# Semaphore bookkeeping of the adjacency-building loop: the Pool turn-column copy and the window-add counter

A Trainium2 kernel in raw Bass, reviewed for correctness before it was run.

## The reference

~~~python
import numpy as np
import jax
import jax.numpy as jnp
def _softmax(x, axis=-1):
    return jax.nn.softmax(x, axis=axis)
def _gelu(x):
    return jax.nn.gelu(x, approximate=True)
def _silu(x):
    return jax.nn.silu(x)
def _sigmoid(x):
    return jax.nn.sigmoid(x)
def _layernorm(x, axis=-1, eps=1e-05):
    m = jnp.mean(x, axis=axis, keepdims=True)
    v = jnp.var(x, axis=axis, keepdims=True)
    return (x - m) / jnp.sqrt(v + eps)
def _scatter_add(tgt, idx, src, axis=0):
    return tgt.at[idx].add(src)
def _segment_sum(src, seg, n):
    return jax.ops.segment_sum(src, seg, n)
kernel_name = 'mk_gnn_resnorm_d2_gnn_r32_5ad928'
def setup_inputs(seed: int=0):
    np.random.seed(seed)
    _w = jnp.asarray
    def _rec_inputs():
        import jax
        import jax.numpy as jnp
        _gk = jax.random.key(seed)
        x = -0.0002117 + 1 * jax.random.normal(jax.random.fold_in(_gk, 1), (3125, 256), jnp.float32)
        src = jax.random.randint(jax.random.fold_in(_gk, 2), (50000,), 0, 3125, jnp.int32)
        dst = jnp.minimum((3125 * jax.random.uniform(jax.random.fold_in(_gk, 3), (50000,)) ** 2.0).astype(jnp.int32), 99999)
        _o = jnp.argsort(dst, stable=True)
        src = src[_o]
        dst = dst[_o]
        return (x, src, dst)
    x, src, dst = _rec_inputs()
    def _L0_gnn_setup():
        import jax, jax.numpy as jnp
        import numpy as np
        N_NODES = 3125
        N_EDGES = 50000
        D = 256
        def _gcn_conv(x, src, dst, W, b, n):
            xw = x @ W
            ones = jnp.ones(dst.shape, dtype=xw.dtype)
            deg = jax.ops.segment_sum(ones, dst, num_segments=n) + 1.0
            dinv = jax.lax.rsqrt(deg)
            coef = dinv[src] * dinv[dst]
            msg = xw[src] * coef[:, None]
            agg = jax.ops.segment_sum(msg, dst, num_segments=n)
            self_loop = (dinv * dinv)[:, None] * xw
            return agg + self_loop + b
        key = jax.random.key(seed)
        ks = jax.random.split(key, 8)
        scale = 1.0 / np.sqrt(D)
        x = jax.random.normal(ks[0], (N_NODES, D), dtype=jnp.float32)
        edge_index = jax.random.randint(ks[1], (2, N_EDGES), 0, N_NODES, dtype=jnp.int64)
        W1 = jax.random.normal(ks[2], (D, D), dtype=jnp.float32) * scale
        b1 = jnp.zeros((D,), dtype=jnp.float32)
        W2 = jax.random.normal(ks[3], (D, D), dtype=jnp.float32) * scale
        b2 = jnp.zeros((D,), dtype=jnp.float32)
        W3 = jax.random.normal(ks[4], (D, D), dtype=jnp.float32) * scale
        b3 = jnp.zeros((D,), dtype=jnp.float32)
        return {'x': x, 'edge_index': edge_index, 'W1': W1, 'b1': b1, 'W2': W2, 'b2': b2, 'W3': W3, 'b3': b3}
    _L0_gnn_all = _L0_gnn_setup()
    _L0_gnn_in = {k: v for k, v in _L0_gnn_all.items() if k in ('W1', 'b1', 'W2', 'b2', 'W3', 'b3')}
    del _L0_gnn_all
    def _L1_gnn_setup():
        import jax, jax.numpy as jnp
        import numpy as np
        N = 3125
        E = 50000
        IN_FEATS = 256
        OUT_FEATS = 256
        MAXK = 32
        def _maxk(x, k):
            _, idx = jax.lax.top_k(x, k)
            rows = jnp.arange(x.shape[0])[:, None]
            mask = jnp.zeros_like(x).at[rows, idx].set(1.0)
            return x * mask
        key = jax.random.key(seed)
        k1, k2, k3, k4, k5 = jax.random.split(key, 5)
        feat = jax.random.normal(k1, (N, IN_FEATS), dtype=jnp.float32)
        W_self = jax.random.normal(k2, (IN_FEATS, OUT_FEATS), dtype=jnp.float32) * (1.0 / np.sqrt(IN_FEATS))
        W_neigh = jax.random.normal(k3, (IN_FEATS, OUT_FEATS), dtype=jnp.float32) * (1.0 / np.sqrt(IN_FEATS))
        src = jax.random.randint(k4, (E,), 0, N, dtype=jnp.int64)
        dst = jax.random.randint(k5, (E,), 0, N, dtype=jnp.int64)
        return {'feat': feat, 'W_self': W_self, 'W_neigh': W_neigh, 'src': src, 'dst': dst}
    _L1_gnn_all = _L1_gnn_setup()
    _L1_gnn_in = {k: v for k, v in _L1_gnn_all.items() if k in ('W_self', 'W_neigh')}
    del _L1_gnn_all
    return {'x': x, 'src': src, 'dst': dst, 'L0_gnn_W1': _L0_gnn_in['W1'], 'L0_gnn_b1': _L0_gnn_in['b1'], 'L0_gnn_W2': _L0_gnn_in['W2'], 'L0_gnn_b2': _L0_gnn_in['b2'], 'L0_gnn_W3': _L0_gnn_in['W3'], 'L0_gnn_b3': _L0_gnn_in['b3'], 'L1_gnn_W_self': _L1_gnn_in['W_self'], 'L1_gnn_W_neigh': _L1_gnn_in['W_neigh']}
def reference(x, src, dst, L0_gnn_W1, L0_gnn_b1, L0_gnn_W2, L0_gnn_b2, L0_gnn_W3, L0_gnn_b3, L1_gnn_W_self, L1_gnn_W_neigh):
    import jax
    import jax.numpy as jnp
    def _L0_gnn_ref(x, edge_index, W1, b1, W2, b2, W3, b3):
        import jax, jax.numpy as jnp
        import numpy as np
        N_NODES = 3125
        N_EDGES = 50000
        D = 256
        def _gcn_conv(x, src, dst, W, b, n):
            xw = x @ W
            ones = jnp.ones(dst.shape, dtype=xw.dtype)
            deg = jax.ops.segment_sum(ones, dst, num_segments=n) + 1.0
            dinv = jax.lax.rsqrt(deg)
            coef = dinv[src] * dinv[dst]
            msg = xw[src] * coef[:, None]
            agg = jax.ops.segment_sum(msg, dst, num_segments=n)
            self_loop = (dinv * dinv)[:, None] * xw
            return agg + self_loop + b
        src, dst = (edge_index[0], edge_index[1])
        n = x.shape[0]
        h = jax.nn.relu(_gcn_conv(x, src, dst, W1, b1, n))
        h = jax.nn.relu(_gcn_conv(h, src, dst, W2, b2, n))
        return _gcn_conv(h, src, dst, W3, b3, n)
    def _L1_gnn_ref(feat, W_self, W_neigh, src, dst):
        import jax, jax.numpy as jnp
        import numpy as np
        N = 3125
        E = 50000
        IN_FEATS = 256
        OUT_FEATS = 256
        MAXK = 32
        def _maxk(x, k):
            _, idx = jax.lax.top_k(x, k)
            rows = jnp.arange(x.shape[0])[:, None]
            mask = jnp.zeros_like(x).at[rows, idx].set(1.0)
            return x * mask
        n = feat.shape[0]
        h_self = feat @ W_self
        h_neigh = feat @ W_neigh
        h_sparse = _maxk(h_neigh, MAXK)
        msg = h_sparse[src]
        summed = jax.ops.segment_sum(msg, dst, num_segments=n)
        deg = jax.ops.segment_sum(jnp.ones((src.shape[0],), dtype=feat.dtype), dst, num_segments=n)
        neigh = summed / jnp.maximum(deg, 1.0)[:, None]
        return h_self + neigh
    edge_index = jnp.stack([src, dst])
    x = _layernorm(x + _L0_gnn_ref(x, edge_index, L0_gnn_W1, L0_gnn_b1, L0_gnn_W2, L0_gnn_b2, L0_gnn_W3, L0_gnn_b3), axis=-1)
    x = _layernorm(x + _L1_gnn_ref(x, L1_gnn_W_self, L1_gnn_W_neigh, src, dst), axis=-1)
    return x
_drawn_inputs = setup_inputs
def setup_inputs(seed=0):
    import zlib
    import numpy as np
    out = dict(_drawn_inputs(seed))
    spreads = {'L0_gnn_b1': (0.0, 0.1), 'L0_gnn_b2': (0.0, 0.1), 'L0_gnn_b3': (0.0, 0.1)}
    factors = {'L0_gnn_W1': 2.835}
    for name, (base, spread) in spreads.items():
        noise = np.random.default_rng([zlib.crc32(name.encode()), seed]).standard_normal(out[name].shape)
        drawn = base * np.exp(spread * noise) if base else spread * noise
        out[name] = jnp.asarray(drawn.astype(out[name].dtype))
    for name, factor in factors.items():
        out[name] = (out[name] * factor).astype(out[name].dtype)
    return out
~~~

## The kernel before

This version passed the check below.

~~~python
import numpy as np
import concourse.bass as bass
from concourse import mybir
from concourse.alu_op_type import AluOpType as ALU
F32 = mybir.dt.float32
F16 = mybir.dt.float16
I32 = mybir.dt.int32
ACT = mybir.ActivationFunctionType
N = 3125
E = 50000
D = 256
TR = 125
NT = N // TR
HB = D // 128
WIN = 20
NW = -(-N // WIN)
AC = NW * WIN
GE = 256
NG = -(-E // GE)
GK = -(-NG // 128)
GL = NG - 128 * (GK - 1)
ELAST = E - GE * (NG - 1)
NS = NW + NG - 1
AHEAD = 3
RING = AHEAD + 1
NSP = NS + RING
UNROLL = 8
assert NS % UNROLL == 0 and E % 128 < 256 and GK == 2
NOWHERE = 40000
ROUND = 1.5 * 2 ** 23
CT = 4
CW = CT * TR
NC = 1 + (NT - 1) // CT
TOPK = 32
GONE = -3.0e38
def chunk(i):
    if isinstance(i, int) and i < 2:
        return (1, CT) if i == 0 else (0, 1)
    return CT * i - (CT - 1), CT
def first_of(i):
    if isinstance(i, int) and i < 2:
        return CT * i
    return CT * i - (CT - 1)
def gnn(nc, x, src, dst, w1, b1, w2, b2, w3, b3, wself, wneigh, out):
    def sb(name, shape, dt):
        return nc.alloc_sbuf_tensor(name, shape, dt).ap()
    def sem(name):
        return nc.alloc_semaphore(name)
    xparts_dram = [nc.dram_tensor(f"xparts{l}", (NT, TR, 2 * D), F16, kind="Internal").ap() for l in range(3)]
    base_dram = nc.dram_tensor("base", (NT, TR, D), F32, kind="Internal").ap()
    AT = sb("AT", [128, NT * AC], F16)
    X = sb("X", [128, NT * 2 * D], F16)
    S = sb("S", [128, 14 * D], F32)
    W = sb("W", [128, HB, 2 * D], F32)
    W3 = sb("W3", [128, HB, D], F32)
    DG = sb("DG", [128, CT * TR], F32)
    B12 = sb("B12", [128, 2, D], F32)
    B3 = sb("B3", [128, D], F32)
    ident = sb("ident", [128, 128], F32)
    ident16 = sb("ident16", [128, TR], F16)
    zero16 = sb("zero16", [128, TR], F16)
    one16 = sb("one16", [128, 1], F16)
    one32 = sb("one32", [128, 1], F32)
    tabs = sb("tabs", [128, 8, NT], F32)
    deg, dinv, sdeg, rdeg, rneigh = (tabs[0:TR, i, :] for i in range(5))
    mhalf = tabs[0:TR, 5, :]
    phalf = tabs[0:TR, 6, :]
    steps_off = sb("steps_off", [1, NS], I32)
    stats = sb("stats", [128, CT, 6], F32)
    mv = sb("mv", [128, CT, 2], F32)
    rstd = sb("rstd", [128, CT], F32)
    top8 = sb("top8", [128, TOPK // 8, 8], F32)
    ATt = AT.rearrange("p (t c) -> p t c", t=NT)
    Xt = X.rearrange("p (t a d) -> p t a d", t=NT, a=2)
    St = S.rearrange("p (k d) -> p k d", d=D)
    DGt = DG.rearrange("p (j n) -> p j n", j=CT)
    keyhot = X[:, 0:RING * 2 * 500].rearrange("p (r h n) -> p r h n", r=RING, h=2)
    o = RING * 2 * 500
    lohot = X[:, o:o + RING * 2 * 126].rearrange("p (r h n) -> p r h n", r=RING, h=2)
    o += RING * 2 * 126
    counted = X[:, o:o + RING * 500].rearrange("p (r n) -> p r n", r=RING)
    o += RING * 500
    ints = X[:, o:o + 4 * 2 * GE].bitcast(I32).rearrange("p (q k e) -> p q k e", q=2, k=2)
    o += 4 * 2 * GE
    flts = X[:, o:o + 4 * 2 * GE].bitcast(F32).rearrange("p (q k e) -> p q k e", q=2, k=2)
    o += 4 * 2 * GE
    grouphot = X[:, o:o + 2 * NS].rearrange("p (k s) -> p k s", k=2)
    o += 2 * NS
    assert o <= NT * 2 * D
    KEYS = NT * WIN
    hi = X[:, 0:1024].bitcast(F32).rearrange("p (k e) -> p k e", k=2)
    wd = X[:, 1024:2048].bitcast(F32).rearrange("p (k e) -> p k e", k=2)
    q16 = X[:, 2048:2048 + 3 * 2 * GE].rearrange("p (q k e) -> p q k e", q=3, k=2)
    gcol16 = X[:, 3584:3584 + 256].rearrange("p (k m) -> p k m", k=2)
    assert 3840 <= RING * 2 * 500
    o = 0
    steptab = S[:, o:o + 4 * NSP].rearrange("p (q h s) -> p q h s", q=2, h=2)
    o += 4 * NSP
    iota_s = S[:, o:o + NS]
    o += NS
    bstep = S[:, o:o + NS]
    o += NS
    iota_key = S[:, o:o + KEYS // 2].bitcast(F16)
    o += KEYS // 2
    iota_lo = S[:, o:o + 64].bitcast(F16)
    o += 64
    lastd = S[:, o:o + 4].bitcast(I32)
    o += 4
    gend = S[:, o:o + 2]
    o += 2
    gprev = S[:, o:o + 2]
    o += 2
    gidx = S[:, o:o + 2]
    o += 2
    turn_lo = S[:, o:o + 2 * UNROLL].rearrange("p (h u) -> p h u", h=2)
    o += 2 * UNROLL
    tmpk = S[:, o:o + NS]
    o += NS
    assert o <= 14 * D, o
    P = nc.alloc_psum_tensor("P", [128, 8, 512], F32).ap()
    s_edges = sem("edges_loaded")
    s_prev = sem("previous_dst_loaded")
    s_wts = sem("weights_loaded")
    s_pc = sem("pool_constants_ready")
    s_dc = sem("dve_constants_ready")
    s_v = sem("dve_step_done")
    s_p = sem("pool_step_done")
    s_zero = sem("at_zeroed")
    s_sel = sem("edges_selected")
    s_tab = sem("step_tables_ready")
    s_key = sem("keyhot_ready")
    s_lo = sem("lohot_ready")
    s_turn = sem("turn_columns_copied")
    s_cnt = sem("window_counted")
    s_cp = sem("counted_copied")
    s_add = sem("counted_added")
    s_diag = sem("self_loops_added")
    s_drow = sem("degree_row_summed")
    s_dcp = sem("degree_row_copied")
    s_dcol = sem("degree_columns_ready")
    s_degc = sem("degrees_copied")
    s_pow = sem("degree_powers_ready")
    s_rd = sem("degree_tables_ready")
    s_xl = [sem(f"x_loaded{i}") for i in range(2)]
    s_xh = sem("x1_high_ready")
    s_x1 = sem("x1_parts_ready")
    s_aev = sem("chunk_evacuated")
    s_dg = sem("diagonals_ready")
    s_w1 = sem("w1_applied")
    s_h = sem("hidden_ready")
    s_wx = sem("next_operand_multiplied")
    s_ph = sem("high_parts_ready")
    s_pl = sem("low_parts_ready")
    s_st = sem("parts_stored")
    s_st3 = [sem(f"last_parts_stored{i}") for i in range(2)]
    s_used = sem("operand_tiles_used")
    s_re = [sem(f"operand_reloaded{i}") for i in range(NC)]
    s_xr = [sem(f"residual_loaded{i}") for i in range(2)]
    s_xb = sem("residual_and_bias_ready")
    s_mv = sem("mean_and_variance_ready")
    s_rs = sem("rstd_ready")
    s_ln = sem("normalised")
    s_tr = sem("x1_transposed")
    s_tc = sem("x1_transpose_copied")
    s_hh = sem("self_and_neighbour_ready")
    s_hn = sem("neighbour_copied")
    s_bs = sem("base_ready")
    s_bst = [sem(f"base_stored{i}") for i in range(2)]
    s_sp = sem("sparse_ready")
    s_wn = sem("neighbour_weights_loaded")
    s_nd = sem("self_loops_removed")
    s_topk = sem("topk_step_done")
    s_out = [sem(f"out_stored{i}") for i in range(2)]
    def edge_rows(a, k):
        n = 128 if k == 0 else GL - 1
        return a[128 * k * GE:(128 * k + n) * GE].rearrange("(g e) -> g e", e=GE), n
    def parts_rows(l, t0, nt):
        return xparts_dram[l][bass.ds(t0, nt), :, :].rearrange("t p e -> p t e")
    def tile_rows(a, t0, nt):
        return a[bass.ds(t0, nt), :, :].rearrange("t p d -> p t d")
    x_t = x.rearrange("(t p) d -> t p d", p=TR)
    out_t = out.rearrange("(t p) d -> t p d", p=TR)
    parts_out = S[:, 8 * D:12 * D].bitcast(F16).rearrange("p (j a d) -> p j a d", j=CT, a=2)
    aggT = St[:, 0:4, :].rearrange("p k d -> p (k d)")[:, 0:2 * CW].rearrange("p (h n) -> p h n", h=2)
    hT = St[:, 4:8, :].rearrange("p k d -> p (k d)")[:, 0:2 * CW].rearrange("p (h n) -> p h n", h=2)
    NXG = -(-NT // 4)
    def chunks(eng, step):
        for i in range(3):
            step(i, i)
        with eng.Fori(0, (NC - 3) // 2) as turn:
            step(2 * turn + 3, 3)
            step(2 * turn + 4, 4)
    def slot2(k, j):
        return (first_of(k) + j) % 2
    def ring_slots(k, nt):
        return St[0:TR, 4 * (k % 2):4 * (k % 2) + nt, :]
    def ring_tile(k, j):
        return St[0:TR, 4 * (k % 2) + j, :]
    last_parts = [St[0:TR, 8 + r, :].bitcast(F16).rearrange("p (a d) -> p a d", a=2) for r in range(2)]
    neigh_row = St[0:TR, 10, :]
    neigh_left = St[0:TR, 11, :]
    sparse_row = St[0:TR, 12, :]
    x1T = [DG[:, r * 2 * TR:(r + 1) * 2 * TR].rearrange("p (h n) -> p h n", h=2) for r in range(2)]
    def agg_bank(li, h):
        return P[:, 2 * (li % 2) + h, :]
    with nc.Block() as block:
        @block.sync
        def _(sp):
            for q, a in ((0, src), (1, dst)):
                rows, n = edge_rows(a, 0)
                sp.dma_start(ints[0:n, q, 0, :], rows).then_inc(s_edges, 16)
            sp.wait_ge(s_dc, 1)
            for q, a in ((0, src), (1, dst)):
                rows, n = edge_rows(a, 1)
                sp.dma_start(ints[0:n, q, 1, :], rows).then_inc(s_edges, 16)
                sp.dma_start(ints[n:n + 1, q, 1, 0:ELAST],
                             a[GE * (NG - 1):E].rearrange("(g e) -> g e", g=1)).then_inc(s_edges, 16)
            last = dst[0:(NG - 1) * GE].rearrange("(g e) -> g e", e=GE)[:, GE - 1:GE]
            sp.dma_start(lastd[1:128, 0:1], last[0:127, :],
                         allow_slow_non_contiguous=True).then_inc(s_prev, 16)
            sp.dma_start(lastd[0:GL, 1:2], last[127:NG - 1, :],
                         allow_slow_non_contiguous=True).then_inc(s_prev, 16)
            for a, dest in ((w1, W[:, :, 0:D]), (w2, W[:, :, D:2 * D]), (w3, W3[:, :, :])):
                sp.dma_start(dest, a.rearrange("(h p) d -> p h d", p=128)).then_inc(s_wts, 16)
            for a, dest in ((b1, B12[:, 0, :]), (b2, B12[:, 1, :]), (b3, B3[:, :])):
                sp.dma_start(dest, a.rearrange("(o d) -> o d", o=1).broadcast_to([128, D])).then_inc(s_wts, 16)
            sp.wait_ge(s_add, NS)
            for g in range(NXG):
                nt = min(4, NT - 4 * g)
                if g >= 2:
                    sp.wait_ge(s_x1, 4 * (g - 1))
                sp.dma_start(St[0:TR, 4 * (g % 2):4 * (g % 2) + nt, :],
                             tile_rows(x_t, 4 * g, nt)).then_inc(s_xl[g % 2], 16)
            def reload(l):
                for q in range(NC):
                    t0, nt = (0, 1) if q == 0 else (4 * q - 3, CT)
                    i = {0: 1, 1: 0}.get(q, q)
                    if l < 2:
                        sp.wait_ge(s_st, 16 * (NC * l + max(i + 1, 2 if q < 2 else 0)))
                    else:
                        done = first_of(i) + nt
                        sp.wait_ge(s_st3[0], 16 * ((done + 1) // 2))
                        sp.wait_ge(s_st3[1], 16 * (done // 2))
                    sp.wait_ge(s_used, NC * NC * l + NC * (NC - 1) + q + 1)
                    sp.dma_start(Xt[0:TR, t0:t0 + nt, :, :].rearrange("p t a d -> p t (a d)"),
                                 parts_rows(l, t0, nt)).then_inc(s_re[q], 16)
            for l in range(2):
                for i in range(NC):
                    t0, nt = chunk(i)
                    sp.wait_ge(s_ph, NT * l + first_of(i) + nt)
                    sp.wait_ge(s_pl, NT * l + first_of(i) + nt)
                    sp.dma_start(parts_rows(l, t0, nt),
                                 parts_out[0:TR, 0:nt, :, :].rearrange("p j a d -> p j (a d)")).then_inc(s_st, 16)
                    if l == 0 and i == NC - 1:
                        sp.wait_ge(s_wx, NC)
                        for a, dest in ((wself, W[:, :, 0:D]), (wneigh, W[:, :, D:2 * D])):
                            sp.dma_start(dest, a.rearrange("(h p) d -> p h d", p=128)).then_inc(s_wn, 16)
                reload(l)
            def load_ring(i, rows):
                t0, nt = chunk(i)
                sp.dma_start(ring_slots(i, nt), tile_rows(rows, t0, nt)).then_inc(s_xr[i % 2], 16)
            sp.wait_ge(s_wx, 2 * NC)
            load_ring(0, x_t)
            load_ring(1, x_t)
            for i in range(NC):
                t0, nt = chunk(i)
                for j in range(nt):
                    o = first_of(i) + j
                    sp.wait_ge(s_bs, o + 1)
                    sp.dma_start(tile_rows(base_dram, t0 + j, 1), ring_slots(i, nt)[:, j:j + 1, :]
                                 ).then_inc(s_bst[i % 2], 16)
                    sp.wait_ge(s_ph, 2 * NT + o + 1)
                    sp.wait_ge(s_pl, 2 * NT + o + 1)
                    sp.dma_start(parts_rows(2, t0 + j, 1), last_parts[o % 2].rearrange("p a d -> p (a d)")
                                 .unsqueeze(1)).then_inc(s_st3[o % 2], 16)
                if i + 2 < NC:
                    sp.wait_ge(s_bst[i % 2], 16 * sum(chunk(c)[1] for c in range(i % 2, i + 1, 2)))
                    load_ring(i + 2, x_t)
            reload(2)
            for r in range(2):
                sp.wait_ge(s_bst[r], 16 * sum(chunk(c)[1] for c in range(r, NC, 2)))
            load_ring(0, base_dram)
            load_ring(1, base_dram)
            for i in range(NC):
                t0, nt = chunk(i)
                sp.wait_ge(s_ln, NT + first_of(i) + nt)
                sp.dma_start(tile_rows(out_t, t0, nt), ring_slots(i, nt)).then_inc(s_out[i % 2], 16)
                if i + 2 < NC:
                    sp.wait_ge(s_out[i % 2], 16 * (i // 2 + 1))
                    load_ring(i + 2, base_dram)
            for r in range(2):
                sp.wait_ge(s_out[r], 16 * len(range(r, NC, 2)))
        @block.gpsimd
        def _(pool):
            done = [0]
            def link(ins):
                done[0] += 1
                ins.then_inc(s_p, 1)
                pool.wait_ge(s_p, done[0])
            link(pool.memset(ident[:, :], 0.0))
            link(pool.affine_select(out=ident[:, :], in_=ident[:, :], compare_op=ALU.not_equal, fill=1.0,
                                    base=0, pattern=[[-1, 128]], channel_multiplier=1))
            link(pool.iota(iota_s, pattern=[[1, NS]], base=0, channel_multiplier=0,
                           allow_small_or_imprecise_dtypes=True))
            link(pool.iota(gidx, pattern=[[128, 2]], base=0, channel_multiplier=1,
                           allow_small_or_imprecise_dtypes=True))
            link(pool.iota(iota_key, pattern=[[1, KEYS]], base=1, channel_multiplier=0,
                           allow_small_or_imprecise_dtypes=True))
            pool.iota(iota_lo, pattern=[[1, 128]], base=0, channel_multiplier=0,
                      allow_small_or_imprecise_dtypes=True).then_inc(s_pc, 1)
            half = NT * AC // 4
            pool.memset(AT[:, 0:2 * half].bitcast(F32), 0.0).then_inc(s_zero, 1)
            pool.wait_ge(s_tab, 1)
            with pool.Fori(0, NS // UNROLL) as turn:
                s = turn * UNROLL
                pool.wait_ge(s_lo, s)
                pool.nop(nofuse=True)
                pool.tensor_copy(turn_lo, steptab[:, 1, :, bass.ds(s, UNROLL)]).then_inc(s_turn, 1)
                pool.wait_ge(s_turn, turn + 1)
                for u in range(UNROLL):
                    pool.wait_ge(s_key, s + u + 1)
                    pool.nop(nofuse=True)
                    for h in range(2):
                        last = pool.tensor_scalar(lohot[:, u % RING, h, 0:TR], iota_lo[:, 0:TR],
                                                  turn_lo[:, h, u:u + 1], None, ALU.is_equal)
                    last.then_inc(s_lo, 1)
            pool.wait_ge(s_degc, 1)
            link(pool.tensor_tensor(dinv, deg, mhalf, ALU.pow))
            pool.tensor_tensor(sdeg, deg, phalf, ALU.pow).then_inc(s_pow, 1)
            def finish_rstd(k, li, nt):
                pool.wait_ge(s_mv, li + 1)
                pool.nop(nofuse=True)
                pool.tensor_scalar(rstd[0:TR, 0:nt], mv[0:TR, 0:nt, 1], 1e-5, None, ALU.add).then_inc(s_p, 1)
                pool.wait_ge(s_p, done[0] + 1 + li)
                pool.tensor_tensor(rstd[0:TR, 0:nt], rstd[0:TR, 0:nt], mhalf[:, 0:nt], ALU.pow).then_inc(s_rs, 1)
            def layer3(i, k):
                t0, nt = chunk(i)
                if k == 0:
                    pool.wait_ge(s_wts, 16 * 6)
                pool.wait_ge(s_xr[k % 2], 8 * (i + 2 - k % 2))
                pool.tensor_tensor(ring_slots(k, nt), ring_slots(k, nt),
                                   B3[0:TR, :].unsqueeze(1).broadcast_to([TR, nt, D]), ALU.add).then_inc(s_xb, 1)
                finish_rstd(k, i, nt)
                for j in range(nt):
                    o = first_of(i) + j
                    pool.wait_ge(s_ph, 2 * NT + o + 1)
                    pool.tensor_tensor(last_parts[slot2(k, j)][:, 1, :], sparse_row,
                                       last_parts[slot2(k, j)][:, 0, :], ALU.subtract).then_inc(s_pl, 1)
            chunks(pool, layer3)
            def layer4(i, k):
                finish_rstd(k, NC + i, chunk(i)[1])
            chunks(pool, layer4)
        @block.scalar
        def _(act):
            with act.Fori(0, NS // UNROLL) as turn:
                s = turn * UNROLL
                for u in range(UNROLL):
                    act.wait_ge(s_cnt, s + u + 1)
                    act.activation(counted[0:TR, u % RING, :], P[0:TR, u % RING, 0:KEYS], ACT.Copy).then_inc(s_cp, 1)
            for c in range(NXG):
                n = min(CW, N - CW * c)
                act.wait_ge(s_drow, c + 1)
                act.activation(S[0:1, 8 * D + 512 * (c % 2):8 * D + 512 * (c % 2) + n], P[0:1, c % 2, 0:n],
                               ACT.Copy).then_inc(s_dcp, 1)
            act.wait_ge(s_rd, 1)
            for t in range(NT):
                act.wait_ge(s_xl[t // 4 % 2], 16 * (t // 8 + 1))
                act.activation(Xt[0:TR, t, 0, :], St[0:TR, t % 8, :], ACT.Copy,
                               scale=dinv[:, t:t + 1]).then_inc(s_xh, 1)
            def high_parts(i, k, l):
                t0, nt = chunk(i)
                act.wait_ge(s_wx, NC * l + i + 1)
                if l or k:
                    act.wait_ge(s_st, 16 * (NC * l + i))
                for j in range(nt):
                    act.activation(parts_out[0:TR, j, 0, :], P[0:TR, 6 + j // 2, (j % 2) * D:(j % 2 + 1) * D],
                                   ACT.Copy, scale=rdeg[:, bass.ds(t0 + j, 1)]).then_inc(s_ph, 1)
            def layer1(i, k):
                t0, nt = chunk(i)
                act.wait_ge(s_used, NC * (i + 1))
                if k:
                    act.wait_ge(s_w1, i)
                act.activation(aggT[:, :, 0:nt * TR], P[:, 2 * (k % 2):2 * (k % 2) + 2, 0:nt * TR],
                               ACT.Copy).then_inc(s_aev, 1)
                high_parts(i, k, 0)
            chunks(act, layer1)
            chunks(act, lambda i, k: high_parts(i, k, 1))
            def layer3(i, k):
                nt = chunk(i)[1]
                def copy_transposed(j):
                    o = first_of(i) + j
                    act.wait_ge(s_tr, o + 1)
                    act.activation(x1T[slot2(k, j)], P[:, 4 + slot2(k, j), 0:2 * TR]
                                   .rearrange("p (h n) -> p h n", h=2), ACT.Copy).then_inc(s_tc, 1)
                copy_transposed(0)
                for j in range(nt):
                    o = first_of(i) + j
                    act.wait_ge(s_bs, o + 1)
                    if k or j:
                        act.wait_ge(s_sp, o)
                    act.activation(neigh_row, P[0:TR, 6 + slot2(k, j), D:2 * D], ACT.Copy).then_inc(s_hn, 1)
                    if j + 1 < nt:
                        copy_transposed(j + 1)
                    act.wait_ge(s_sp, o + 1)
                    if k >= 3:
                        act.wait_ge(s_st3[slot2(k, j)], 8 * (o - slot2(k, j)))
                    elif o >= 2:
                        act.wait_ge(s_st3[o % 2], 16 * (o // 2))
                    act.activation(last_parts[slot2(k, j)][:, 0, :], sparse_row, ACT.Copy).then_inc(s_ph, 1)
            chunks(act, layer3)
        @block.vector
        def _(dve):
            done = [0]
            def link(ins):
                done[0] += 1
                ins.then_inc(s_v, 1)
                dve.wait_ge(s_v, done[0])
            dve.memset(ints[0:GL, 0, 1, :], 0)
            link(dve.memset(ints[0:GL, 1, 1, :], NOWHERE))
            dve.memset(lastd[0:1, 0:1], 0)
            dve.memset(mhalf, -0.5)
            dve.memset(phalf, 0.5)
            dve.memset(zero16[:, :], 0.0)
            dve.memset(one16[:, :], 1.0)
            dve.memset(one32[:, :], 1.0).then_inc(s_dc, 1)
            quarter = NT * AC // 4
            dve.memset(steptab[:, :, :, NS:NSP], 0.0)
            dve.memset(AT[:, 2 * quarter:4 * quarter].bitcast(F32), 0.0).then_inc(s_zero, 1)
            dve.wait_ge(s_edges, 16 * 6)
            dve.wait_ge(s_prev, 32)
            dve.wait_ge(s_pc, 1)
            srcf, dstf = flts[:, 0, :, :], flts[:, 1, :, :]
            for k, n in ((0, 128), (1, GL)):
                dve.tensor_copy(srcf[0:n, k, :], ints[0:n, 0, k, :])
                link(dve.tensor_copy(dstf[0:n, k, :], ints[0:n, 1, k, :]))
                for a, b, size in ((hi, srcf, TR), (wd, dstf, WIN)):
                    link(dve.tensor_scalar(a[0:n, k, :], b[0:n, k, :], (size - 1) / 2, 1.0 / size,
                                           ALU.subtract, ALU.mult))
                    link(dve.tensor_scalar(a[0:n, k, :], a[0:n, k, :], ROUND, None, ALU.add))
                    link(dve.tensor_scalar(a[0:n, k, :], a[0:n, k, :], ROUND, None, ALU.subtract))
                link(dve.scalar_tensor_tensor(q16[0:n, 1, k, :], hi[0:n, k, :], -float(TR), srcf[0:n, k, :],
                                              ALU.mult, ALU.add))
                link(dve.scalar_tensor_tensor(dstf[0:n, k, :], wd[0:n, k, :], -float(WIN), dstf[0:n, k, :],
                                              ALU.mult, ALU.add))
                link(dve.scalar_tensor_tensor(q16[0:n, 0, k, :], hi[0:n, k, :], float(WIN), dstf[0:n, k, :],
                                              ALU.mult, ALU.add))
                link(dve.tensor_copy(q16[0:n, 2, k, :], wd[0:n, k, :]))
                link(dve.tensor_tensor(gend[0:n, k:k + 1], wd[0:n, k, GE - 1:GE], gidx[0:n, k:k + 1], ALU.add))
                link(dve.tensor_copy(gprev[0:n, k:k + 1], lastd[0:n, k:k + 1]))
                link(dve.tensor_scalar(gprev[0:n, k:k + 1], gprev[0:n, k:k + 1], (WIN - 1) / 2, 1.0 / WIN,
                                       ALU.subtract, ALU.mult))
                link(dve.tensor_scalar(gprev[0:n, k:k + 1], gprev[0:n, k:k + 1], ROUND, None, ALU.add))
                link(dve.tensor_scalar(gprev[0:n, k:k + 1], gprev[0:n, k:k + 1], ROUND, None, ALU.subtract))
                link(dve.scalar_tensor_tensor(gprev[0:n, k:k + 1], gprev[0:n, k:k + 1], -1.0,
                                              gidx[0:n, k:k + 1], ALU.add, ALU.add))
                link(dve.tensor_scalar(tmpk[0:n, :], iota_s[0:n, :], gprev[0:n, k:k + 1], None, ALU.is_gt))
                link(dve.scalar_tensor_tensor(grouphot[0:n, k, :], iota_s[0:n, :], gend[0:n, k:k + 1],
                                              tmpk[0:n, :], ALU.is_le, ALU.mult))
                dve.tensor_scalar(gcol16[0:n, k, :], iota_s[0:n, 0:128], 0.0, gidx[0:n, k:k + 1],
                                  ALU.mult, ALU.add).then_inc(s_v, 1)
                done[0] += 1
            dve.tensor_copy(ident16[:, :], ident[:, 0:TR]).then_inc(s_diag, 1)
            dve.wait_ge(s_sel, 1)
            link(dve.scalar_tensor_tensor(bstep, P[:, 6, 0:NS], -1.0, iota_s, ALU.mult, ALU.add))
            link(dve.tensor_scalar(steps_off[0:1, :], bstep[0:1, :], float(WIN), None, ALU.mult))
            for h in range(2):
                link(dve.tensor_tensor(tmpk, bstep, P[:, 4 + h, 0:NS], ALU.is_equal))
                link(dve.scalar_tensor_tensor(steptab[:, 0, h, 0:NS], P[:, h, 0:NS], 1.0, tmpk,
                                              ALU.add, ALU.mult))
                link(dve.tensor_copy(steptab[:, 1, h, 0:NS], P[:, 2 + h, 0:NS]))
            dve.sem_inc(s_tab, 1)
            def keyhots(s, slot):
                for h in range(2):
                    last = dve.tensor_scalar(keyhot[:, slot, h, :], iota_key,
                                             steptab[:, 0, h, bass.ds(s, 1)], None, ALU.is_equal)
                last.then_inc(s_key, 1)
            for s in range(AHEAD):
                keyhots(s, s)
            dve.wait_ge(s_zero, 2)
            with dve.Fori(0, NS // UNROLL) as turn:
                s = turn * UNROLL
                _, cols = nc.values_load_multi_w_load_instructions(
                    steps_off[0:1, bass.ds(s, UNROLL)], engines=[mybir.EngineType.DVE],
                    min_val=0, max_val=WIN * (NW - 1),
                    skip_runtime_bounds_check_because="windows are numbered 0 to NW - 1")
                for u in range(UNROLL):
                    keyhots(s + u + AHEAD, (u + AHEAD) % RING)
                    dve.wait_ge(s_cp, s + u + 1)
                    dve.wait_ge(s_add, s + u)
                    place = ATt[0:TR, :, bass.ds(cols[u], WIN)]
                    dve.tensor_tensor(place, place, counted[0:TR, u % RING, :]
                                      .rearrange("p (t c) -> p t c", c=WIN), ALU.add).then_inc(s_add, 1)
            def diagonal(op, s_done):
                step = AC + TR
                d = AT[0:TR, 0:(NT - 1) * step].rearrange("p (t c) -> p t c", c=step)[:, :, 0:TR]
                dve.tensor_tensor(d, d, ident16[0:TR, :].unsqueeze(1).broadcast_to([TR, NT - 1, TR]), op)
                d = AT[0:TR, (NT - 1) * step:(NT - 1) * step + TR]
                dve.tensor_tensor(d, d, ident16[0:TR, :], op).then_inc(s_done, 1)
            dve.wait_ge(s_add, NS)
            diagonal(ALU.add, s_diag)
            dve.wait_ge(s_dcol, 1)
            link(dve.tensor_copy(deg, P[0:TR, 2, 0:NT]))
            dve.sem_inc(s_degc, 1)
            link(dve.reciprocal(rdeg, deg))
            link(dve.tensor_scalar(rneigh, deg, -1.0, 1.0, ALU.add, ALU.max))
            link(dve.reciprocal(rneigh, rneigh))
            dve.wait_ge(s_pow, 1)
            dve.sem_inc(s_rd, 1)
            for t in range(NT):
                dve.wait_ge(s_xh, t + 1)
                dve.scalar_tensor_tensor(Xt[0:TR, t, 1, :], St[0:TR, t % 8, :], dinv[:, t:t + 1],
                                         Xt[0:TR, t, 0, :], ALU.mult, ALU.subtract).then_inc(s_x1, 1)
            def diagonals(i):
                t0, nt = chunk(i)
                for j in range(nt):
                    last = dve.tensor_scalar(DGt[0:TR, j, :], ident[0:TR, 0:TR], sdeg[:, bass.ds(t0 + j, 1)],
                                             None, ALU.mult)
                last.then_inc(s_dg, 1)
            def low_parts(i, l):
                t0, nt = chunk(i)
                for j in range(nt):
                    if j % 2 == 0:
                        dve.wait_ge(s_ph, NT * l + first_of(i) + min(j + 2, nt))
                    dve.scalar_tensor_tensor(parts_out[0:TR, j, 1, :],
                                             P[0:TR, 6 + j // 2, (j % 2) * D:(j % 2 + 1) * D],
                                             rdeg[:, bass.ds(t0 + j, 1)], parts_out[0:TR, j, 0, :],
                                             ALU.mult, ALU.subtract).then_inc(s_pl, 1)
            def layer1(i, k):
                nt = chunk(i)[1]
                if k:
                    dve.wait_ge(s_w1, i)
                diagonals(i)
                dve.wait_ge(s_w1, i + 1)
                if k:
                    dve.wait_ge(s_wx, i)
                dve.tensor_scalar(hT[:, :, 0:nt * TR], P[:, 4:6, 0:nt * TR], 0.0, None, ALU.max).then_inc(s_h, 1)
                low_parts(i, 0)
            chunks(dve, layer1)
            def layer2(i, k):
                nt = chunk(i)[1]
                if k:
                    dve.wait_ge(s_used, NC * (NC + i))
                diagonals(i)
                dve.wait_ge(s_used, NC * (NC + i + 1))
                dve.wait_ge(s_wx, NC + i)
                b = 2 * ((NC + k) % 2)
                dve.tensor_scalar(hT[:, :, 0:nt * TR], P[:, b:b + 2, 0:nt * TR], 0.0, None, ALU.max
                                  ).then_inc(s_h, 1)
                low_parts(i, 1)
            chunks(dve, layer2)
            def normalise(i, k, li, bank, scale, count):
                t0, nt = chunk(i)
                base = done[0]
                for j in range(nt):
                    last = dve.scalar_tensor_tensor(ring_tile(k, j),
                                                    P[0:TR, bank + j // 2, (j % 2) * D:(j % 2 + 1) * D],
                                                    scale[:, bass.ds(t0 + j, 1)], ring_tile(k, j),
                                                    ALU.mult, ALU.add)
                last.then_inc(s_aev, 1)
                dve.wait_ge(s_aev, NC + li + 1)
                for j in range(nt):
                    last = dve.bn_stats(stats[0:TR, j, :], ring_tile(k, j))
                last.then_inc(s_v, 1)
                dve.wait_ge(s_v, base + li + 1)
                dve.nop(nofuse=True)
                for j in range(nt):
                    last = dve.bn_aggr(mv[0:TR, j, :], stats[0:TR, j, :])
                last.then_inc(s_mv, 1)
                dve.wait_ge(s_rs, li + 1)
                dve.wait_ge(s_mv, li + 1)
                for j in range(nt):
                    dve.tensor_scalar(ring_tile(k, j), ring_tile(k, j), mv[0:TR, j, 0:1], rstd[0:TR, j:j + 1],
                                      ALU.subtract, ALU.mult).then_inc(s_ln, 1)
            rounds = TOPK // 8
            s_top = s_topk
            def layer3(i, k):
                t0, nt = chunk(i)
                dve.wait_ge(s_used, NC * (2 * NC + i + 1))
                dve.wait_ge(s_xb, i + 1)
                normalise(i, k, i, 2 * ((2 * NC + k) % 2), dinv, 0)
                for j in range(nt):
                    o = first_of(i) + j
                    dve.wait_ge(s_hh, o + 1)
                    dve.tensor_tensor(ring_tile(k, j), ring_tile(k, j), P[0:TR, 6 + slot2(k, j), 0:D], ALU.add
                                      ).then_inc(s_bs, 1)
                    dve.wait_ge(s_hn, o + 1)
                    dve.nop(nofuse=True)
                    n = (2 * rounds) * o
                    row = neigh_row
                    for r in range(rounds):
                        dve.max(top8[0:TR, r, :], row).then_inc(s_top, 1)
                        dve.wait_ge(s_top, n + 2 * r + 1)
                        dve.nop(nofuse=True)
                        dve.match_replace(neigh_left, top8[0:TR, r, :], row, GONE).then_inc(s_top, 1)
                        dve.wait_ge(s_top, n + 2 * r + 2)
                        dve.nop(nofuse=True)
                        row = neigh_left
                    dve.wait_ge(s_pl, 2 * NT + o)
                    dve.scalar_tensor_tensor(sparse_row, neigh_left, GONE, neigh_row, ALU.is_le, ALU.mult
                                             ).then_inc(s_sp, 1)
            chunks(dve, layer3)
            dve.wait_ge(s_used, NC * (3 * NC))
            diagonal(ALU.subtract, s_nd)
            def layer4(i, k):
                dve.wait_ge(s_used, NC * (3 * NC + i + 1))
                dve.wait_ge(s_xr[k % 2], 16 * (4 - k % 2) + 8 * (i + 2 - k % 2))
                normalise(i, k, NC + i, 2 * ((3 * NC + k) % 2), rneigh, NT)
            chunks(dve, layer4)
        @block.tensor
        def _(pe):
            pe.wait_ge(s_diag, 1)
            blocks = ((0, 128), (1, GL))
            for q in range(3):
                for h in range(2):
                    for k, n in blocks:
                        pe.matmul(P[:, 2 * q + h, 0:NS], q16[0:n, q, k, 128 * h:128 * h + 128],
                                  grouphot[0:n, k, :], start=k == 0, stop=k == 1)
            for k, n in blocks:
                last = pe.matmul(P[:, 6, 0:NS], gcol16[0:n, k, :], grouphot[0:n, k, :], start=k == 0, stop=k == 1)
            last.then_inc(s_sel, 1)
            pe.wait_ge(s_tab, 1)
            with pe.Fori(0, NS // UNROLL) as turn:
                s = turn * UNROLL
                for u in range(UNROLL):
                    pe.wait_ge(s_key, s + u + 1)
                    pe.wait_ge(s_lo, s + u + 1)
                    for h in range(2):
                        last = pe.matmul(P[0:TR, u % RING, 0:KEYS], lohot[:, u % RING, h, 0:TR],
                                         keyhot[:, u % RING, h, :], start=h == 0, stop=h == 1)
                    last.then_inc(s_cnt, 1)
            pe.wait_ge(s_diag, 2)
            for c in range(NXG):
                n = min(CW, N - CW * c)
                if c >= 2:
                    pe.wait_ge(s_dcp, c - 1)
                for t in range(NT):
                    last = pe.matmul(P[0:1, c % 2, 0:n], one16[0:TR, :], ATt[0:TR, t, CW * c:CW * c + n],
                                     start=t == 0, stop=t == NT - 1)
                last.then_inc(s_drow, 1)
                pe.wait_ge(s_dcp, c + 1)
                for j in range(n // TR):
                    col = 8 * D + 512 * (c % 2) + j * TR
                    last = pe.matmul(P[0:TR, 2, CT * c + j:CT * c + j + 1], S[0:1, col:col + TR],
                                     one32[0:1, 0:1], start=True, stop=True)
            last.then_inc(s_dcol, 1)
            def agg_group(k, l, t0, nt, tile, n, first, final):
                if first and l >= 2:
                    for j in range(0, nt, 2):
                        w = min(2, nt - j) * D
                        pe.matmul(P[0:TR, 2 * (k % 2) + j // 2, 0:w], zero16[0:TR, :], AT[0:TR, 0:w],
                                  start=True, stop=False)
                for u in range(n):
                    t = tile + u
                    if l < 2:
                        rhs = AT[0:TR, bass.ds(t * AC + t0 * TR, nt * TR)]
                        for h in range(2):
                            for a in range(2):
                                lhs = X[0:TR, bass.ds(t * 2 * D + a * D + h * 128, 128)]
                                last = pe.matmul(P[:, 2 * (k % 2) + h, 0:nt * TR], lhs, rhs,
                                                 start=first and u == 0 and a == 0,
                                                 stop=final and u == n - 1 and a == 1)
                    else:
                        for j in range(nt):
                            lhs = AT[0:TR, bass.ds(t * AC + (t0 + j) * TR, TR)]
                            for a in range(2):
                                rhs = X[0:TR, bass.ds(t * 2 * D + a * D, D)]
                                last = pe.matmul(P[0:TR, 2 * (k % 2) + j // 2, (j % 2) * D:(j % 2 + 1) * D],
                                                 lhs, rhs, start=False,
                                                 stop=final and u == n - 1 and a == 1
                                                 and (j % 2 == 1 or j == nt - 1))
                return last
            def aggregate(i, k, l, between):
                t0, nt = chunk(i)
                kk = NC * l + k
                for q in range(NC):
                    if k == 0 and l == 0:
                        pe.wait_ge(s_x1, 4 * q + 1)
                    elif k == 0:
                        pe.wait_ge(s_re[q], 16 * l)
                    last = agg_group(kk, l, t0, nt, 0 if q == 0 else 4 * q - 3, 1 if q == 0 else CT,
                                     q == 0, q == NC - 1)
                    last.then_inc(s_used, 1)
                    between(q)
            def diag_bias(bank, l, nt):
                for h in range(2):
                    for j in range(nt):
                        pe.matmul(P[:, bank + h, j * TR:(j + 1) * TR], B12[0:TR, l, 128 * h:128 * h + 128],
                                  DGt[0:TR, j, :], start=False, stop=False)
            def apply_w1(i):
                t0, nt = chunk(i)
                pe.wait_ge(s_aev, i + 1)
                pe.wait_ge(s_dg, i + 1)
                for kt in range(2):
                    for h in range(2):
                        last = pe.matmul(P[:, 4 + h, 0:nt * TR], W[:, kt, 128 * h:128 * h + 128],
                                         aggT[:, kt, 0:nt * TR], start=kt == 0, stop=kt == 1)
                    if kt == 0:
                        diag_bias(4, 0, nt)
                last.then_inc(s_w1, 1)
            def next_operand(i, l):
                nt = chunk(i)[1]
                pe.wait_ge(s_h, NC * l + i + 1)
                if not (isinstance(i, int) and i == 0 and l == 0):
                    pe.wait_ge(s_pl, NT * l + first_of(i))
                for j in range(nt):
                    for kt in range(2):
                        w = W[:, kt, D:2 * D] if l == 0 else W3[:, kt, :]
                        last = pe.matmul(P[0:TR, 6 + j // 2, (j % 2) * D:(j % 2 + 1) * D],
                                         hT[:, kt, j * TR:(j + 1) * TR], w, start=kt == 0, stop=kt == 1)
                last.then_inc(s_wx, 1)
            pe.wait_ge(s_wts, 16 * 6)
            def layer1(i, k):
                def between(q):
                    if k and q == 2:
                        apply_w1(i - 1)
                    if k and q == 5:
                        next_operand(i - 1, 0)
                if k >= 2:
                    pe.wait_ge(s_aev, i - 1)
                aggregate(i, k, 0, between)
            chunks(pe, layer1)
            apply_w1(NC - 1)
            next_operand(NC - 1, 0)
            def layer2(i, k):
                def between(q):
                    if k and q == 3:
                        next_operand(i - 1, 1)
                    if q == 5:
                        pe.wait_ge(s_dg, NC + i + 1)
                        diag_bias(2 * ((NC + k) % 2), 1, chunk(i)[1])
                pe.wait_ge(*((s_aev, 6 + i) if k < 2 else (s_h, NC + i - 1)))
                aggregate(i, k, 1, between)
            chunks(pe, layer2)
            next_operand(NC - 1, 1)
            def transpose_x1(i, k, j):
                o = first_of(i) + j
                pe.wait_ge(s_ln, o + 1)
                if k or j >= 2:
                    pe.wait_ge(s_tc, o - 1)
                for h in range(2):
                    last = pe.transpose(P[:, 4 + slot2(k, j), h * TR:(h + 1) * TR],
                                        ring_tile(k, j)[:, 128 * h:128 * h + 128], ident[0:TR, 0:TR])
                last.then_inc(s_tr, 1)
            def self_and_neighbour(i, k, j):
                o = first_of(i) + j
                pe.wait_ge(s_tc, o + 1)
                if k or j >= 2:
                    pe.wait_ge(s_bs, o - 1)
                    pe.wait_ge(s_hn, o - 1)
                for h in range(2):
                    last = pe.matmul(P[0:TR, 6 + slot2(k, j), :], x1T[slot2(k, j)][:, h, :], W[:, h, :],
                                     start=h == 0, stop=h == 1)
                last.then_inc(s_hh, 1)
            def tile_work(i, k, q):
                nt = chunk(i)[1]
                if 1 <= q <= nt:
                    transpose_x1(i, k, q - 1)
                if 2 <= q <= nt + 1:
                    self_and_neighbour(i, k, q - 2)
            def layer3(i, k):
                pe.wait_ge(*((s_h, 2 * NC - 1 + i) if k < 2 else (s_aev, NC + i - 1)))
                prev = {1: 0, 2: 1, 3: 2, 4: 3}
                aggregate(i, k, 2, (lambda q: tile_work(i - 1, prev[k], q)) if k else (lambda q: None))
            pe.wait_ge(s_wn, 32)
            chunks(pe, layer3)
            for q in range(1, CT + 2):
                tile_work(NC - 1, 4, q)
            pe.wait_ge(s_nd, 1)
            def layer4(i, k):
                pe.wait_ge(s_aev, 2 * NC + i - 1)
                aggregate(i, k, 3, lambda q: None)
            chunks(pe, layer4)
def kernel(x, src, dst, L0_gnn_W1, L0_gnn_b1, L0_gnn_W2, L0_gnn_b2, L0_gnn_W3, L0_gnn_b3, L1_gnn_W_self,
           L1_gnn_W_neigh):
    import concourse.bacc as bacc
    from concourse.bass_utils import run_bass_kernel_spmd as run
    nc = bacc.Bacc("TRN2", target_bir_lowering=False, num_devices=1)
    arrays, args = {}, []
    given = [("x", x), ("src", src), ("dst", dst), ("w1", L0_gnn_W1), ("b1", L0_gnn_b1), ("w2", L0_gnn_W2),
             ("b2", L0_gnn_b2), ("w3", L0_gnn_W3), ("b3", L0_gnn_b3), ("wself", L1_gnn_W_self),
             ("wneigh", L1_gnn_W_neigh)]
    for name, a in given:
        a = np.ascontiguousarray(a)
        arrays[f"in_{name}"] = a
        args.append(nc.dram_tensor(f"in_{name}", a.shape, mybir.dt.from_np(a.dtype), kind="ExternalInput").ap())
    args.append(nc.dram_tensor("out", (N, D), F32, kind="ExternalOutput").ap())
    gnn(nc, *args)
    r = run(nc, [arrays], core_ids=[0])
    return r.results[0]["out"]
~~~

## The change

The loop that builds the adjacency counts should contain no wait whose target is zero on its first trip. The window-add semaphore therefore gets one initial increment once the adjacency matrix is zeroed, and every wait on it moves up by one. On Pool, each turn's copy of the low-digit columns is issued directly behind the previous turn's compares, which saves a wait and a nop per turn of eight steps.

~~~diff
--- before.py
+++ after.py
@@ -223,9 +223,9 @@
             for a, dest in ((w1, W[:, :, 0:D]), (w2, W[:, :, D:2 * D]), (w3, W3[:, :, :])):
                 sp.dma_start(dest, a.rearrange("(h p) d -> p h d", p=128)).then_inc(s_wts, 16)
             for a, dest in ((b1, B12[:, 0, :]), (b2, B12[:, 1, :]), (b3, B3[:, :])):
                 sp.dma_start(dest, a.rearrange("(o d) -> o d", o=1).broadcast_to([128, D])).then_inc(s_wts, 16)
-            sp.wait_ge(s_add, NS)
+            sp.wait_ge(s_add, NS + 1)
             for g in range(NXG):
                 nt = min(4, NT - 4 * g)
                 if g >= 2:
                     sp.wait_ge(s_x1, 4 * (g - 1))
@@ -312,10 +312,8 @@
             pool.memset(AT[:, 0:2 * half].bitcast(F32), 0.0).then_inc(s_zero, 1)
             pool.wait_ge(s_tab, 1)
             with pool.Fori(0, NS // UNROLL) as turn:
                 s = turn * UNROLL
-                pool.wait_ge(s_lo, s)
-                pool.nop(nofuse=True)
                 pool.tensor_copy(turn_lo, steptab[:, 1, :, bass.ds(s, UNROLL)]).then_inc(s_turn, 1)
                 pool.wait_ge(s_turn, turn + 1)
                 for u in range(UNROLL):
                     pool.wait_ge(s_key, s + u + 1)
@@ -476,8 +474,9 @@
                 last.then_inc(s_key, 1)
             for s in range(AHEAD):
                 keyhots(s, s)
             dve.wait_ge(s_zero, 2)
+            dve.sem_inc(s_add, 1)
             with dve.Fori(0, NS // UNROLL) as turn:
                 s = turn * UNROLL
                 _, cols = nc.values_load_multi_w_load_instructions(
                     steps_off[0:1, bass.ds(s, UNROLL)], engines=[mybir.EngineType.DVE],
@@ -485,9 +484,9 @@
                     skip_runtime_bounds_check_because="windows are numbered 0 to NW - 1")
                 for u in range(UNROLL):
                     keyhots(s + u + AHEAD, (u + AHEAD) % RING)
                     dve.wait_ge(s_cp, s + u + 1)
-                    dve.wait_ge(s_add, s + u)
+                    dve.wait_ge(s_add, s + u + 1)
                     place = ATt[0:TR, :, bass.ds(cols[u], WIN)]
                     dve.tensor_tensor(place, place, counted[0:TR, u % RING, :]
                                       .rearrange("p (t c) -> p t c", c=WIN), ALU.add).then_inc(s_add, 1)
             def diagonal(op, s_done):
@@ -495,9 +494,9 @@
                 d = AT[0:TR, 0:(NT - 1) * step].rearrange("p (t c) -> p t c", c=step)[:, :, 0:TR]
                 dve.tensor_tensor(d, d, ident16[0:TR, :].unsqueeze(1).broadcast_to([TR, NT - 1, TR]), op)
                 d = AT[0:TR, (NT - 1) * step:(NT - 1) * step + TR]
                 dve.tensor_tensor(d, d, ident16[0:TR, :], op).then_inc(s_done, 1)
-            dve.wait_ge(s_add, NS)
+            dve.wait_ge(s_add, NS + 1)
             diagonal(ALU.add, s_diag)
             dve.wait_ge(s_dcol, 1)
             link(dve.tensor_copy(deg, P[0:TR, 2, 0:NT]))
             dve.sem_inc(s_degc, 1)
~~~

## The check

The check is the build for the chip, then a run in the instruction-level simulator with its race detector on. The run must end, and the outputs must be finite and agree with the reference within bounds. The ways it can end:

A. it passes
B. a data race: two accesses to the same memory (SBUF, PSUM or DRAM) that nothing orders, a PSUM bank conflict among them
C. a semaphore race: a wait that different increments can meet, or an increment or clear that is not ordered with a wait and can change what the wait sees
D. deadlock or hang: instructions wait on each other for ever, whether the build finds the cycle, the simulator stops, or the run times out
E. NaN or inf turns up in an output or on the way
F. wrong values: finite, but they differ from the reference by more than the check allows
G. a read of memory that was never written or still holds another tile's data, or an access out of bounds
H. the build refuses the kernel: no space, an operand or instruction that the hardware rules do not allow, or a check of the builder such as low-precision accumulation
I. the chip stops the program with an error

## The review, before the run

Sizes: NW = 157, NG = 196, NS = 352. With UNROLL = 8, each of the four engine loops makes 44 trips.

**`s_add` renumbering.**
- The increments are one `dve.sem_inc(s_add, 1)` after `dve.wait_ge(s_zero, 2)`, plus 352 from the window adds. The total is 353 = NS + 1.
- All three waiters moved: SP to `NS + 1`, the DVE loop to `s + u + 1`, and the DVE wait before `diagonal` to `NS + 1`. No other engine waits on `s_add`.
- The first add waits for 1, which only the `sem_inc` can supply. Add number m waits for m + 1, which needs all m earlier adds. No early or ambiguous release exists.
- The read-modify-write of `place` in overlapping windows stays ordered. Safe.

**`lohot` ring, RING = 4.**
- The deleted `s_lo` wait did not protect this ring.
- Pool waits `s_key >= s + u + 1`. `keyhots(m)` is issued at DVE step m − 3, after DVE has waited for `s_cp >= m - 3`.
- That wait implies the matmul of step m − 4 is done, and that matmul itself waited on `s_lo >= m - 3`. Slot reuse is ordered for both the PE reads and Pool's own earlier write. Safe.

**`counted` and the PSUM banks `u % RING`.** Their `s_key`, `s_cnt` and `s_cp` chains are unchanged.

**Later reuse of S.**
- SP's x loads cover S columns 0–2047, where `steptab` lies. The degree-row copy of ACT covers `turn_lo`, at about columns 2452–2467.
- Both follow add 352. Add 352 follows `s_cp` 352, then `s_cnt` 352, then PE's wait on `s_lo` 352. All Pool reads are finished by then. Safe.

**`turn_lo`, the doubtful place.**
- It is one buffer of 2 × 8 columns. Each turn `pool.tensor_copy(turn_lo, ...)` rewrites all of it, and the compares read `turn_lo[:, h, u:u + 1]` as pointer scalars.
- Read after write is still ordered by `pool.wait_ge(s_turn, turn + 1)`.
- The opposite direction, the next turn's write after this turn's reads, was ordered by `pool.wait_ge(s_lo, s)`, which is gone.
- Take turn 1, s = 8. Pool's last wait before the copy is `s_key >= 8`, for step 7. Through DVE, ACT and PE this proves the matmul of step 3, so `s_lo >= 4`.
- The compares of steps 4 to 7, which read columns 4 to 7 for both h, have no completion that Pool has observed. The copy overwrites exactly those columns. The same holds at each later turn.
- Only Pool program order remains. Reader and writer use the same partitions, so the same Q7 core handles both. The Trainium skill's "GPSIMD Engine Reference" says a core starts an instruction once its share of the previous one is done, so wrong values on the chip are unlikely.
- The same page says completion does not hold back the next Pool instruction. A checker that requires a completion before a conflicting access would report this pair. Elsewhere the kernel puts a semaphore between its dependent Pool instructions, through `link` and `s_p`.

**Hang.** Removing a wait cannot create a cycle, and every remaining target is reachable.

**Build.** `sem_inc` on DVE is already used for `s_tab`. The copy keeps its operands. No shapes, layouts or dtypes change.

**Numerics and uninitialised reads.** No arithmetic changes. `s_tab` still gates Pool's first read of `steptab`, and both halves of AT are still zeroed before the first add.

The least trusted place is the `turn_lo` copy at the head of Pool's loop. The doubt is whether the detector accepts Pool program order for a write after a read. No line of code closes it.

Chances: A 44%, B 50%, C 2%, D 1%, E 0.5%, F 1%, G 0.5%, H 0.5%, I 0.5%.

Forecast: B

## The result

The version failed with a data race.

~~~text
RaceCondition: Single-core race (core 0)
WRITE(S) without proper synchronization with prior op READ(S) which is Pool instruction #22, but this WRITE is only synchronized with Pool instructions through #21.
Prior Instruction I-425 :  PL TensorScalarPtr out=[dt.float16@X_set+4000:[[12800, 128], [1, 125]]] in=[dt.float16@S_set+4756:[[7168, 128], [1, 125]], dt.float32@S_set+2456:[[3584, 128], [1, 1]]] op0=AluOpType.is_equal reverse0=False op1=AluOpType.bypass reverse1=False apply_transpose=False is_tensor_scalar_addr=False is_scalar_tensor_tensor=False is_tensor_tensor_scan=False negate_second_output=False 
Current Instruction I-385 :  PL TensorCopy out=[dt.float32@S_set+2452:[[3584, 128], [1, 16]]] in=[dt.float32@S_set:R[Pool_tmp_392][[3584, 128], [356, 2], [1, 8]]]  update:S[turn_columns_copied]++1
  Fi
~~~

## The repair

A later version passed the same check. Against the failing version:

~~~diff
--- before.py
+++ after.py
@@ -311,8 +311,11 @@
             half = NT * AC // 4
             pool.memset(AT[:, 0:2 * half].bitcast(F32), 0.0).then_inc(s_zero, 1)
             pool.wait_ge(s_tab, 1)
+            pool.sem_inc(s_lo, 1)
             with pool.Fori(0, NS // UNROLL) as turn:
                 s = turn * UNROLL
+                pool.wait_ge(s_lo, s + 1)
+                pool.nop(nofuse=True)
                 pool.tensor_copy(turn_lo, steptab[:, 1, :, bass.ds(s, UNROLL)]).then_inc(s_turn, 1)
                 pool.wait_ge(s_turn, turn + 1)
                 for u in range(UNROLL):
@@ -622,7 +625,7 @@
                 s = turn * UNROLL
                 for u in range(UNROLL):
                     pe.wait_ge(s_key, s + u + 1)
-                    pe.wait_ge(s_lo, s + u + 1)
+                    pe.wait_ge(s_lo, s + u + 2)
                     for h in range(2):
                         last = pe.matmul(P[0:TR, u % RING, 0:KEYS], lohot[:, u % RING, h, 0:TR],
                                          keyhot[:, u % RING, h, :], start=h == 0, stop=h == 1)
~~~

## Which parts matter

Each of these was run through the same check:

- only the part of the repair at lines 314 to 316 (from `with pool.Fori(0, NS // UNROLL) as turn:`) of the failing version: failed with a data race ("RaceCondition: Single-core race (core 0) / WRITE(X) without proper synchronization with prior op READ(X) which is PE instruction #15, but this WRITE is only synchronized with PE instructions through #14. / Prior Instruction I-2989 :  PE Matmult wait:S[lohot_ready]>=R[PE_tmp_2985] out=[dt.float32@P_set:[[4096, 125], [1, 500]]] in=[dt.float16@X_set:[[12800, 128], [1, 500]], dt.float16@X_set+4000:[[12800, 128], [1, 125]]] start_tensor_calc=True stop_tensor_calc=False tile_size=(128, 128) tile_position=(0, 0) ")
- only the part of the repair at lines 625 to 625 (from `pe.wait_ge(s_lo, s + u + 1)`) of the failing version: failed with a data race, as before

## Why

The fault is the deletion of `pool.wait_ge(s_lo, s)` and its nop at the head of Pool's loop. Each turn, `pool.tensor_copy(turn_lo, ...)` rewrites all 16 columns of one buffer. The previous turn's compares read those columns as pointer scalars, `turn_lo[:, h, u:u + 1]`. The deleted wait was the only proof that all those reads had completed.

The addresses in the message fit. In S, `turn_lo` begins at 1424 + 352 + 352 + 250 + 64 + 4 + 2 + 2 + 2 = 2452, which is the copy's output. The prior instruction reads `S_set+2456`, so its column is h = 0, u = 4. Its output `X_set+4000` is `lohot` slot 0, h = 0, which agrees because 4 % RING = 0.

The number fits the first turn too. The kernel issues seven Pool instructions before the loop, and the first copy follows. Steps 0 to 3 take two compares each. The first compare of step 4 is then at least #17 in the first turn and at least #34 in the second, so #22 is the first turn's. The conflicting copy is then the second turn's.

The boundary follows from the waits before that copy:
- Pool's last wait is `s_key` >= 8, for step 7.
- `keyhots(7)` is issued at DVE step 4, after DVE has seen `s_cp` >= 4.
- That needs `s_cnt` >= 4, so the matmul of step 3, so `s_lo` >= 4.

Compares 0 to 3 are therefore proven complete. The first unproven one is step 4, h = 0.

The line that orders the copy after those reads is `pool.wait_ge(s_lo, s + 1)`. With `pool.sem_inc(s_lo, 1)` in front of the loop, s + 1 means that all s earlier steps have finished. This is a real completion wait, not a way of hiding the pair from the detector. The PE line `pe.wait_ge(s_lo, s + u + 2)` does not cure the `turn_lo` race. It belongs to the offset of one.

The runs of parts show that the two hunks need each other:
- With the Pool hunk alone, PE's old target of 1 for step 0 is met by the `sem_inc`, before any compare. PE issues 14 selection matmuls first, so #15 is the first matmul of step 0. The printed message shows a write to X not ordered after that read. The writer is cut off; the Pool compare into `lohot` slot 0 is the one that fits.
- With the PE line alone, the check still ends in a data race, whose text is not printed. By the counts, PE's last target would be 353 against 352 increments, a hang. That was not run to the end.

A smaller repair is to restore the two deleted lines as they stood, with PE's wait unchanged. That combination with the new `s_add` numbering was not run.

The `s_add` renumbering has nothing to do with the failure: the repaired version keeps it and passes. No run isolates `pool.nop(nofuse=True)`, so its need is not settled.

## On a chip

Probably only the checker objects, though nothing shown ran on a chip. The compares and the copy use the same 128 partitions, and the Trainium skill's page "GPSIMD Engine Reference" gives each Q7 core its own 16 partitions and lets it start an instruction only after finishing its own share of the one before; the stale reads it reports involve partitions written by a different core. That page does not measure this write-after-read, so the conclusion is drawn from its account of dispatch.

## The review in hindsight

The review was right and named the very pair. The deciding step was to ask what Pool has observed when it reaches the copy: "this proves the matmul of step 3, so `s_lo >= 4`", which left "The compares of steps 4 to 7" unproven. The tool reported step 4, h = 0, the first of them.

Keeping the two directions apart also mattered. The remaining `s_turn` wait orders the copy before the reads, and it could be mistaken for cover of the reads before the next copy.

Two things were loose. "The copy overwrites exactly those columns" is inexact, since the copy rewrites all 16 and only the unproven ones conflict. The 44% for a pass rested on whether Pool program order would be accepted. The deleted wait, placed with its nop directly before the copy and with a target covering every earlier compare, was evidence in the code that this order had been supplied on purpose.

## What to carry to other kernels

When a wait is deleted, list every buffer it covered and in which direction; a remaining wait for write-then-read does not order the next trip's write after this trip's reads. Trace what the other waits prove in numbers: a ring kept ahead by several steps proves only the older steps, and here left the last four of eight open. In this run the race detector did not take same-engine program order on Pool as order between a read and a later write. When a semaphore gets an initial increment, move every waiter in the same edit, for a waiter left behind is released one step early.
